# A change to a kernel

A Trainium2 kernel in raw Bass. Each change is traced through the code before it is run; then its result is given, and at the end why.

## The inputs

From the reference program:

~~~python
kernel_name = 'mk_hybrid_d2_jaxref_r8_0ae5a7'
~~~

The reference program's inputs, by name, type and shape:

~~~text
L0_attn_a_x: float32 [1, 2048, 128]
L0_attn_a_W_in: float32 [512, 128]
L0_attn_a_conv_w: float32 [256, 1, 4]
L0_attn_a_conv_b: float32 [256]
L0_attn_a_W_B: float32 [64, 256]
L0_attn_a_W_C: float32 [256, 64]
L0_attn_a_D_param: float32 [256]
L0_attn_a_W_out: float32 [128, 256]
L0_attn_a_ln_gamma: float32 [128]
L0_attn_a_ln_beta: float32 [128]
L0_attn_b_Wq: float32 [128, 128]
L0_attn_b_bq: float32 [128]
L0_attn_b_Wk: float32 [128, 128]
L0_attn_b_bk: float32 [128]
L0_attn_b_Wv: float32 [128, 128]
L0_attn_b_bv: float32 [128]
L0_attn_b_Wo: float32 [128, 128]
L0_attn_b_bo: float32 [128]
L0_attn_b_W1: float32 [128, 512]
L0_attn_b_b1: float32 [512]
L0_attn_b_W2: float32 [512, 128]
L0_attn_b_b2: float32 [128]
L0_attn_b_ln1_w: float32 [128]
L0_attn_b_ln1_b: float32 [128]
L0_attn_b_ln2_w: float32 [128]
L0_attn_b_ln2_b: float32 [128]
L0_ffn_Wr: float32 [128, 9]
L0_ffn_Wg: float32 [9, 128, 352]
L0_ffn_Wu: float32 [9, 128, 352]
L0_ffn_Wd: float32 [9, 352, 128]
L1_attn_a_Wq: float32 [128, 128]
L1_attn_a_Wk: float32 [128, 128]
L1_attn_a_Wv: float32 [128, 128]
L1_attn_a_Wo: float32 [128, 128]
L1_attn_b_bind_key: float32 [128]
L1_attn_b_unbind_key: float32 [128]
L1_attn_b_gate: float32 [1]
L1_attn_b_decay: float32 []
L1_ffn_norm1_w: float32 [128]
L1_ffn_norm2_w: float32 [128]
L1_ffn_wq: float32 [128, 128]
L1_ffn_wk: float32 [128, 128]
L1_ffn_wv: float32 [128, 128]
L1_ffn_wo: float32 [128, 128]
L1_ffn_router_w: float32 [128, 8]
L1_ffn_sh_gate: float32 [128, 256]
L1_ffn_sh_up: float32 [128, 256]
L1_ffn_sh_down: float32 [256, 128]
L1_ffn_e_gate: float32 [8, 128, 256]
L1_ffn_e_up: float32 [8, 128, 256]
L1_ffn_e_down: float32 [8, 256, 128]
~~~

## The kernel

This version passes the check below. Parts that the changes do not touch are left out, as marked.

~~~python
import concourse.bass as bass
from concourse import mybir
from contextlib import ExitStack
fp32 = mybir.dt.float32
bf16 = mybir.dt.bfloat16
u32 = mybir.dt.uint32
ALU = mybir.AluOpType
ACT = mybir.ActivationFunctionType
AX = mybir.AxisListType
P = 128
N_TOK = 2048
D = 128
TILES = N_TOK // P
CHUNK = 512
CHUNKS = N_TOK // CHUNK
TPC = CHUNK // P
HEADS = 16
HD = D // HEADS
# ... lines 19 to 25 left out
PARTS = 3
STACK = PARTS * PARTS * HD
SHIFT_AT = 96
# ... lines 29 to 33 left out
        self.sem = sem
        self.at = 0
    def after(self, n):
        return self.sem, self.at + n
    def passed(self, n):
        self.at = self.at + n
# ... lines 40 to 44 left out
    def sbuf(self, name, shape, dt=fp32):
        return self.ctx.enter_context(self.nc.sbuf_tensor(name, shape, dt))
    def signal(self, name):
        if name not in self.signals:
            self.signals[name] = Signal(self.ctx.enter_context(self.nc.semaphore(name)))
        return self.signals[name]
class Chain:
    def __init__(self, engine, signal):
        self.engine = engine
        self.signal = signal
        self.n = 0
        self.offset = 0
    def mark(self, ins):
        ins.then_inc(self.signal.sem, 1)
        self.n += 1
    def link(self, ins):
        self.mark(ins)
        self.engine.wait_ge(*self.signal.after(self.offset + self.n))
def bank(c, n, width=CHUNK):
    return c.ps[:, n * CHUNK:n * CHUNK + width]
def constants_stage(c):
    nc = c.nc
    built = c.signal("const_built")
    zeroed = c.signal("const_zeroed")
    loaded = c.signal("const_loaded")
    n_loaded = [0]
    n_pool = [0]
    with nc.Block() as block:
        @block.gpsimd
        def _(pool):
            def step(ins):
                ins.then_inc(built.sem, 1)
                n_pool[0] += 1
                pool.wait_ge(*built.after(n_pool[0]))
            def keep(view, width, base, coef, step_, fill):
                step(pool.affine_select(out=view, in_=view, compare_op=ALU.is_ge, fill=fill, base=base,
                                        pattern=[[step_, width]], channel_multiplier=coef))
            step(pool.memset(c.minus_half[:], -0.5))
            step(pool.memset(c.ident[:], 0.0))
            step(pool.affine_select(out=c.ident[:], in_=c.ident[:], compare_op=ALU.not_equal, fill=1.0,
                                    base=0, pattern=[[-1, P]], channel_multiplier=1))
            step(pool.tensor_copy(c.ident16[:], c.ident[:]))
            step(pool.memset(c.flip[:], 0.0))
            for total in (0, D):
                step(pool.affine_select(out=c.flip[:], in_=c.flip[:], compare_op=ALU.not_equal, fill=1.0,
                                        base=-total, pattern=[[1, P]], channel_multiplier=1))
            step(pool.iota(c.expert_ids_i[:], pattern=[[1, 16]], base=0, channel_multiplier=0))
            step(pool.tensor_copy(c.expert_ids[:], c.expert_ids_i[:]))
            for n, back in enumerate((128, 63)):
                for first in (False, True):
                    m = c.mask_q[:, n, 1 if first else 0, :]
                    step(pool.memset(m, 0.0))
                    keep(m, 2 * P, P, 1, -1, MASKED)
                    keep(m, 2 * P, back - P, -1, 1, MASKED)
                    if first:
                        keep(m, 2 * P, -P, 0, 1, MASKED)
                m = c.mask_k[:, n, :]
                step(pool.memset(m, 0.0))
                keep(m, 2 * P, 0, -1, 1, MASKED)
                keep(m, 2 * P, back, 1, -1, MASKED)
        @block.vector
# ... lines 106 to 116 stand in the diff
            def load(dst, src):
                sp.dma_start(dst, src).then_inc(loaded.sem, 16)
                n_loaded[0] += 1
            load(c.x[:], c.i["L0_attn_a_x"].rearrange("b (t p) d -> p (b t) d", p=P))
            for name, dst in c.columns.items():
                for n in range(dst.shape[1]):
                    load(dst[:, n:n + 1], c.i[name][n * P:(n + 1) * P].rearrange("(p o) -> p o", o=1))
            for name, dst in c.rows.items():
                load(dst, c.i[name].partition_broadcast(P))
            load(c.conv_w[:], c.i["L0_attn_a_conv_w"].rearrange("(n p) o k -> p n (o k)", p=P))
            load(c.w_in[:], c.i["L0_attn_a_W_in_T"])
            load(c.w_b[:], c.i["L0_attn_a_W_B_T"].rearrange("(n p) s -> p n s", p=P))
            load(c.w_c[:], c.i["L0_attn_a_W_C_T"])
            load(c.w_out[:], c.i["L0_attn_a_W_out_T"].rearrange("(n p) d -> p n d", p=P))
            load(c.w1[:], c.i["L0_attn_b_W1"])
            load(c.w2[:], c.i["L0_attn_b_W2"].rearrange("(n p) d -> p n d", p=P))
            load(c.router0[:], c.i["L0_ffn_Wr"])
            load(c.router1[:], c.i["L1_ffn_router_w"])
            for n, name in enumerate(c.proj_names):
                load(c.proj[:, n, :], c.i[name])
            for s, name in enumerate(("bind", "unbind")):
                key = c.i[f"L1_attn_b_{name}_key"].rearrange("(o n) -> o n", o=1)
                for half in range(2):
# ... lines 140 to 146 stand in the diff
    eps = RMS_EPS if rms else LN_EPS
    chain_s = c.signal("dve_chain")
    stats_ready = c.signal("norm_stats_ready")
    rstd_ready = c.signal("norm_rstd_ready")
    tile_ready = c.signal("norm_tile_ready")
    bank_ready = c.signal("norm_bank_ready")
    bank_taken = c.signal("norm_bank_taken")
    links = [0]
    with nc.Block() as block:
        @block.vector
        def _(dve):
            chain = Chain(dve, chain_s)
            for t in range(TILES):
                ins = nc.vector.bn_stats(c.bn[:, t, :], src[:, t, :])
            chain.link(ins)
            for t in range(TILES):
                ins = nc.vector.bn_aggr(c.mv[:, t, :], c.bn[:, t, :])
            if rms:
                chain.link(ins)
                chain.link(nc.vector.tensor_tensor(c.mean2[:], c.mv[:, :, 0], c.mv[:, :, 0], ALU.mult))
                ins = nc.vector.tensor_tensor(c.mv[:, :, 1], c.mv[:, :, 1], c.mean2[:], ALU.add)
            ins.then_inc(stats_ready.sem, 1)
            dve.wait_ge(*rstd_ready.after(2))
            for t in range(TILES):
                if rms:
                    ins = nc.vector.tensor_scalar(dst[:, t, :], src[:, t, :], c.rstd[:, t:t + 1], None, ALU.mult)
                else:
                    ins = nc.vector.tensor_scalar(dst[:, t, :], src[:, t, :], c.mv[:, t, 0:1], c.rstd[:, t:t + 1],
                                                  ALU.subtract, ALU.mult)
                ins.then_inc(tile_ready.sem, 1)
            links[0] = chain.n
        @block.gpsimd
        def _(pool):
            pool.wait_ge(*stats_ready.after(1))
            pool.tensor_scalar(c.rstd[:], c.mv[:, :, 1], eps, None, ALU.add).then_inc(rstd_ready.sem, 1)
            pool.wait_ge(*rstd_ready.after(1))
            pool.tensor_tensor(c.rstd[:], c.rstd[:], c.minus_half[:], ALU.pow).then_inc(rstd_ready.sem, 1)
        if transpose:
            @block.tensor
            def _(pe):
                for t in range(TILES):
                    pe.wait_ge(*tile_ready.after(t + 1))
                    out = bank(c, t // TPC)[:, (t % TPC) * P:(t % TPC + 1) * P]
                    ins = nc.tensor.transpose(out, dst[:, t, :], c.ident[:])
                    if t % TPC == TPC - 1:
                        ins.then_inc(bank_ready.sem, 1)
            @block.scalar
            def _(act):
                for b in range(CHUNKS):
                    act.wait_ge(*bank_ready.after(b + 1))
                    out = c.ht[:, b * CHUNK:(b + 1) * CHUNK]
                    if scale is None:
                        nc.scalar.activation(out, bank(c, b), ACT.Copy).then_inc(bank_taken.sem, 1)
                    else:
                        nc.scalar.activation(out, bank(c, b), ACT.Identity, scale=scale,
                                             bias=shift if shift is not None else 0.0).then_inc(bank_taken.sem, 1)
# ... lines 203 to 209 left out
def state_space_stage(c):
# ... lines 211 to 228 left out
    with nc.Block() as block:
        @block.tensor
        def _(pe):
            for b in range(2 * blocks):
                for k in range(CHUNKS):
# ... lines 234 to 236 left out
                    nc.tensor.matmul(bank(c, n % 8), c.w_in[:, b * P:(b + 1) * P],
                                     c.ht[:, k * CHUNK:(k + 1) * CHUNK], start=True, stop=True).then_inc(proj_ready.sem, 1)
            pe.wait_ge(*u_ready.after(blocks))
            pe.wait_ge(*proj_taken.after(4 * blocks * 2))
            for k in range(CHUNKS):
                for b in range(blocks):
                    ins = nc.tensor.matmul(bank(c, k)[0:STATE, :], c.w_b[:, b, :], u[:, b, k * CHUNK:(k + 1) * CHUNK],
# ... lines 244 to 246 left out
            for b in range(blocks):
                for k in range(CHUNKS):
                    nc.tensor.matmul(bank(c, b * CHUNKS + k), c.w_c[:, b * P:(b + 1) * P],
                                     c.state[0:STATE, k * CHUNK:(k + 1) * CHUNK], start=True, stop=True).then_inc(y_ready.sem, 1)
# ... lines 251 to 258 left out
        def _(act):
            for n in range(2 * blocks * CHUNKS):
                b, k = n // CHUNKS, n % CHUNKS
                act.wait_ge(*proj_ready.after(n + 1))
                if b < blocks:
                    out = xin[:, b, k * CHUNK:(k + 1) * CHUNK]
                    nc.scalar.activation(out, bank(c, n % 8), ACT.Copy).then_inc(proj_taken.sem, 1)
                else:
                    out = gate[:, b - blocks, k * CHUNK:(k + 1) * CHUNK]
# ... lines 268 to 271 left out
            for k in range(CHUNKS):
                act.wait_ge(*bu_ready.after(k + 1))
                nc.scalar.activation(c.bu[0:STATE, k * CHUNK:(k + 1) * CHUNK], bank(c, k)[0:STATE, :], ACT.Copy,
                                     scale=0.05).then_inc(bu_taken.sem, 1)
        @block.vector
        def _(dve):
            chain = Chain(dve, chain_s)
            chain.link(nc.vector.memset(c.decay[:], 0.95))
            for b in range(blocks):
# ... lines 281 to 283 left out
                for back in range(1, TAPS):
                    tail = c.conv[:, b, back:N_TOK]
                    ins = nc.vector.scalar_tensor_tensor(tail, xin[:, b, 0:N_TOK - back], c.conv_w[:, b, PAD - back:TAPS - back],
# ... lines 287 to 291 left out
            nc.vector.tensor_tensor_scan(c.state[0:STATE, :], c.decay[0:STATE, 0:1].broadcast_to((STATE, N_TOK)),
                                         c.bu[0:STATE, :], 0.0, ALU.mult, ALU.add).then_inc(state_ready.sem, 1)
            for b in range(blocks):
                for k in range(CHUNKS):
                    part = u[:, b, k * CHUNK:(k + 1) * CHUNK]
# ... lines 297 to 299 left out
                    nc.vector.tensor_tensor(part, part, gate[:, b, k * CHUNK:(k + 1) * CHUNK],
                                            ALU.mult).then_inc(y_taken.sem, 1)
            for k in range(CHUNKS):
                dve.wait_ge(*out_ready.after(k + 1))
                tiles = c.h[:, k * TPC:(k + 1) * TPC, :]
                nc.vector.tensor_tensor(tiles, tiles, bank(c, k).rearrange("p (t d) -> p t d", d=D), ALU.add).then_inc(added.sem, 1)
# ... lines 306 to 318 left out
def add_stage(c, dst, *terms, row=None, scale_row=None):
# ... lines 320 to 322 left out
    def along(r):
        return r.rearrange("p (o d) -> p o d", o=1).broadcast_to((P, TILES, D))
    with nc.Block() as block:
        @block.vector
        def _(dve):
            chain = Chain(dve, chain_s)
            for term in terms:
                if scale_row is not None:
                    chain.link(nc.vector.tensor_tensor(term[:], term[:], along(scale_row), ALU.mult))
                chain.link(nc.vector.tensor_tensor(dst[:], dst[:], term[:], ALU.add))
            if row is not None:
# ... lines 334 to 336 left out
def hologram_stage(c):
# ... lines 338 to 348 left out
    with nc.Block() as block:
        @block.sync
        def _(sp):
            sp.dma_start(c.keys_dram, c.keys_twice[0:2, :]).then_inc(written.sem, 16)
            sp.wait_ge(*written.after(16))
            for s in range(2):
                src = bass.AP(c.keys_dram.tensor, s * 2 * D, [[1, D], [1, D]])
# ... lines 356 to 375 left out
        def _(dve):
# ... lines 377 to 383 left out
            nc.vector.tensor_tensor_scan(c.big[:, 0, :], c.decay[:, 0:1].broadcast_to((P, N_TOK)), c.ht[:], 0.0,
                                         ALU.mult, ALU.add).then_inc(scan_ready.sem, 1)
            for k in range(CHUNKS):
                dve.wait_ge(*out_ready.after(k + 1))
                tiles = c.h[:, k * TPC:(k + 1) * TPC, :]
                nc.vector.tensor_tensor(tiles, tiles, bank(c, 4 + k).rearrange("p (t d) -> p t d", d=D), ALU.add).then_inc(added.sem, 1)
# ... lines 390 to 392 left out
def project_stage(c, w, bq=None, bk=None, bv=None):
# ... lines 394 to 403 left out
    with nc.Block() as block:
        @block.tensor
        def _(pe):
            for n in range(2):
                for k in range(CHUNKS):
                    nc.tensor.matmul(bank(c, n * CHUNKS + k), c.proj[:, w + n, :], c.ht[:, k * CHUNK:(k + 1) * CHUNK],
# ... lines 410 to 415 left out
                if t % TPC == TPC - 1:
                    ins.then_inc(v_ready.sem, 1)
        @block.scalar
        def _(act):
            for n, (b, taken) in enumerate(((bq, q_taken), (bk, k_taken))):
                for k in range(CHUNKS):
                    act.wait_ge(*qk_ready.after(n * CHUNKS + k + 1))
                    nc.scalar.activation(c.big[:, n, k * CHUNK:(k + 1) * CHUNK], bank(c, n * CHUNKS + k), ACT.Identity,
                                         bias=b if b is not None else 0.0).then_inc(taken.sem, 1)
            for k in range(CHUNKS):
                act.wait_ge(*v_ready.after(k + 1))
                nc.scalar.activation(c.v[:, k * TPC:(k + 1) * TPC, :].rearrange("p t d -> p (t d)"), bank(c, k),
                                     ACT.Copy).then_inc(v_taken.sem, 1)
        def split(engine, e, n, k, split_done):
            cols = slice(k * CHUNK, (k + 1) * CHUNK)
            x, part = c.big[:, n, cols], c.parts[:, n, :, cols]
            for s in range(2):
                engine.tensor_copy(part[:, s, :], x).then_inc(split_done.sem, 1)
                e.wait_ge(*split_done.after(SPLIT_STEPS * k + 2 * s + 1))
                engine.tensor_tensor(x, x, part[:, s, :], ALU.subtract).then_inc(split_done.sem, 1)
                e.wait_ge(*split_done.after(SPLIT_STEPS * k + 2 * s + 2))
            engine.tensor_copy(part[:, 2, :], x).then_inc(split_done.sem, 1)
        @block.vector
        def _(dve):
            for k in range(CHUNKS):
                dve.wait_ge(*q_taken.after(k + 1))
                split(nc.vector, dve, 0, k, q_split)
            if bv is not None:
                dve.wait_ge(*v_taken.after(CHUNKS))
                nc.vector.tensor_tensor(c.v[:], c.v[:], bv.rearrange("p (o d) -> p o d", o=1).broadcast_to((P, TILES, D)),
                                        ALU.add)
        @block.gpsimd
        def _(pool):
            for k in range(CHUNKS):
                pool.wait_ge(*k_taken.after(k + 1))
                split(nc.gpsimd, pool, 1, k, k_split)
        @block.sync
        def _(sp):
            for k in range(CHUNKS):
                cols = slice(k * CHUNK, (k + 1) * CHUNK)
                for n, ready in enumerate((q_split, k_split)):
                    sp.wait_ge(*ready.after(SPLIT_STEPS * (k + 1)))
                    sp.dma_start(c.parts_dram[n, :, :, cols].rearrange("s p n -> p s n"), c.parts[:, n, :, cols])\
                        .then_inc(stored.sem, 16)
            sp.wait_ge(*stored.after(2 * CHUNKS * 16))
    qk_ready.passed(2 * CHUNKS)
    q_taken.passed(CHUNKS)
    k_taken.passed(CHUNKS)
    v_ready.passed(CHUNKS)
    v_taken.passed(CHUNKS)
    q_split.passed(CHUNKS * SPLIT_STEPS)
    k_split.passed(CHUNKS * SPLIT_STEPS)
    stored.passed(2 * CHUNKS * 16)
# ... lines 469 to 478 stand in the diff
    exp_done = c.signal("head_exp_done")
    pv_done = c.signal("head_pv_done")
    out_taken = c.signal("head_out_taken")
    out_stored = [c.signal(f"head_out_stored_{p}") for p in range(2)]
    small = c.signal("head_small_steps")
    full = window is None
    scale = float(HD) ** -0.5
    MAX_UNITS = TILES * CHUNKS if full else TILES // 2
    EXP_UNITS = TILES * N_TOK // UNIT if full else TILES * 2 * P // UNIT
# ... lines 488 to 493 stand in the diff
        def max_unit(w):
            out = bank(c, 4 + w % 2)
            if w >= 2:
                pe.wait_ge(*max_taken.after(s * MAX_UNITS + (w - 1)))
            elif type(s) is not int or s > 0:
# ... lines 499 to 505 stand in the diff
                    t = 2 * w + j
# ... lines 507 to 519 stand in the diff
            at = 2 * (u % 2)
            if full:
                kb, half = u // 2, u % 2
                for j in range(2):
                    col = half * UNIT + j * CHUNK
                    ins = nc.tensor.matmul(bank(c, at + j), k_[:, kb * P:(kb + 1) * P], q[:, col:col + CHUNK],
                                           start=True, stop=True)
            else:
                for j in range(4):
                    kb = 4 * u + j
                    width = 2 * P if kb < TILES - 1 else P
                    out = c.ps[:, at * CHUNK + j * 2 * P:at * CHUNK + j * 2 * P + width]
                    nc.tensor.matmul(out, c.ident16[:], c.mask_k[:, window, 0:width], start=True, stop=False)
                    ins = nc.tensor.matmul(out, k_[:, kb * P:(kb + 1) * P], q[:, kb * P:kb * P + width], start=False, stop=True)
            ins.then_inc(st_ready.sem, 1)
        def pv_step(kb):
            v = c.v_head[:, 1 - p]
            for g in range(4):
                out = c.ps[OUT_ROWS * g:OUT_ROWS * (g + 1), 6 * CHUNK:7 * CHUNK]
                unit = c.prob[:, (2 * kb + g // 2) % P_UNITS, (g % 2) * CHUNK:(g % 2 + 1) * CHUNK]
                ins = nc.tensor.matmul(out, v[:, kb, :], unit, start=(kb == 0), stop=(kb == TILES - 1), skip_group_check=True)
            ins.then_inc(pv_done.sem, 1)
        def pv_window():
            v = c.v_head[:, 1 - p]
            half = EXP_UNITS * (1 - p)
            for j in range(TPC):
                if with_max:
                    shift_rows(pe, s, j)
                for own in range(2):
                    for g in range(4):
                        t = TPC * g + j
                        kb = t if own else t - 1
                        if kb < 0:
                            continue
                        col = (kb % 4) * 2 * P + (0 if own else P)
                        first = j == 0 and (own == 0 or t == 0)
                        ins = nc.tensor.matmul(c.ps[OUT_ROWS * g:OUT_ROWS * (g + 1), 6 * CHUNK + j * P:6 * CHUNK + (j + 1) * P],
                                               v[:, kb, :], c.prob[:, half + kb // 4, col:col + P],
                                               start=first, stop=(own == 1), skip_group_check=True)
            ins.then_inc(pv_done.sem, 1)
        w = 0
# ... lines 561 to 567 stand in the diff
                    for half in range(2):
                        if with_max:
                            for _ in range(3 - half):
                                if w < MAX_UNITS:
                                    max_unit(w)
                                    w += 1
                        exp_unit(2 * kb + half)
                        if with_max and kb >= SHIFT_KB:
                            shift_rows(pe, s, 2 * (kb - SHIFT_KB) + half)
                    if kb >= 1:
                        pv_wait(pe, s, kb - 1)
                        pv_step(kb - 1)
                pv_wait(pe, s, TILES - 1)
                pv_step(TILES - 1)
            else:
                for u in range(EXP_UNITS):
                    if with_max:
                        max_unit(2 * u)
                        max_unit(2 * u + 1)
                    exp_unit(u)
                pv_wait(pe, s, 0)
                pv_window()
        else:
            while w < MAX_UNITS:
                max_unit(w)
                w += 1
            for k in range(CHUNKS):
                shift_rows(pe, s, k)
    def shift_rows(pe, s, k):
        if k == 0:
            pe.wait_ge(*small.after((s + 1) * SMALL))
        if k or type(s) is not int or s:
            pe.wait_ge(*shift_taken.after(s * CHUNKS + k))
        for j in range(TPC):
            ins = nc.tensor.matmul(c.ps[SHIFT_AT:SHIFT_AT + PARTS, 7 * CHUNK + j * P:7 * CHUNK + (j + 1) * P],
                                   c.shift[:, :, k * TPC + j], c.ident16[:], start=True, stop=True)
        ins.then_inc(shift_ready.sem, 1)
    def take_shift(act, p, s, k):
        act.wait_ge(*shift_ready.after(s * CHUNKS + k + 1))
        nc.scalar.activation(c.q_exp[SHIFT_AT:SHIFT_AT + PARTS, p, k * CHUNK:(k + 1) * CHUNK],
                             c.ps[SHIFT_AT:SHIFT_AT + PARTS, 7 * CHUNK:8 * CHUNK], ACT.Copy).then_inc(shift_taken.sem, 1)
    def pv_wait(pe, s, kb):
        if kb == 0:
            pe.wait_ge(*v_staged.after(s))
            if type(s) is not int or s > 1:
                pe.wait_ge(*out_taken.after(s - 1))
        units = 2 * (kb + 1) if full else EXP_UNITS
        pe.wait_ge(*exp_done.after((s - 1) * EXP_UNITS + units))
    def step_scalar(act, p, i, with_max, with_exp):
        s = 2 * i + p
        if not with_exp:
            for k in range(CHUNKS):
                take_shift(act, p, s, k)
            return
        for u in range(EXP_UNITS):
            act.wait_ge(*st_ready.after((s - 1) * EXP_UNITS + u + 1))
            if full:
                buf = u % P_UNITS
                if u >= P_UNITS or type(s) is not int or s > 1:
                    act.wait_ge(*pv_done.after((s - 1) * PV_STEPS + (u - P_UNITS) // 2 + 1))
            else:
                buf = EXP_UNITS * (1 - p) + u
                if type(s) is not int or s > 2:
                    act.wait_ge(*pv_done.after(s - 2))
            width = UNIT if full or u < EXP_UNITS - 1 else UNIT - P
            nc.scalar.activation(c.prob[:, buf, 0:width], c.ps[:, 2 * (u % 2) * CHUNK:2 * (u % 2) * CHUNK + width],
                                 ACT.Exp, scale=scale).then_inc(exp_done.sem, 1)
            if full and with_max and u >= 2 * SHIFT_KB:
                take_shift(act, p, s, u - 2 * SHIFT_KB)
        if not full and with_max:
            for k in range(CHUNKS):
                take_shift(act, p, s, k)
    def step_vector(dve, p, i, with_max, with_exp):
        s = 2 * i + p
        if with_max:
            for w in range(MAX_UNITS):
                dve.wait_ge(*max_ready.after(s * MAX_UNITS + w + 1))
                if full:
                    nc.vector.reduce_max(c.mx[:, w // CHUNKS, w % CHUNKS:w % CHUNKS + 1], bank(c, 4 + w % 2), AX.X)\
                        .then_inc(max_taken.sem, 1)
                else:
                    nc.vector.reduce_max(c.mx[:, 2 * w:2 * w + 2, 0], bank(c, 4 + w % 2).rearrange("p (a n) -> p a n", a=2), AX.X)\
                        .then_inc(max_taken.sem, 1)
            dve.wait_ge(*max_taken.after((s + 1) * MAX_UNITS))
            cols = CHUNKS if full else 1
            base = s * SMALL
            nc.vector.tensor_reduce(c.rowmax[:], c.mx[:, :, 0:cols], AX.X, ALU.max, negate=True).then_inc(small.sem, 1)
            dve.wait_ge(*small.after(base + 1))
            if type(s) is not int or s > 0:
                dve.wait_ge(*shift_ready.after(s * CHUNKS))
            for part in range(2):
                nc.vector.tensor_copy(c.shift[:, part, :], c.rowmax[:]).then_inc(small.sem, 1)
                dve.wait_ge(*small.after(base + 2 * part + 2))
                nc.vector.tensor_tensor(c.rowmax[:], c.rowmax[:], c.shift[:, part, :], ALU.subtract).then_inc(small.sem, 1)
                dve.wait_ge(*small.after(base + 2 * part + 3))
            nc.vector.tensor_copy(c.shift[:, 2, :], c.rowmax[:]).then_inc(small.sem, 1)
        if with_exp:
            dve.wait_ge(*pv_done.after(s * PV_STEPS))
            if type(s) is not int or s > 2:
                dve.wait_ge(*out_stored[1 - p].after((i - 1 + p) * 16))
            nc.vector.tensor_copy(c.out_head[:, 1 - p, :], bank(c, 6)).then_inc(out_taken.sem, 1)
    def step_pool(pool, p, i, with_max):
        s = 2 * i + p
        if with_max:
            if type(s) is not int or s > 1:
# ... lines 673 to 691 stand in the diff
        dst = c.out_dram[s - 1] if type(s) is int else c.out_dram[bass.ds(s - 1, 1)].rearrange("o p n -> (o p) n")
        sp.dma_start(dst, c.out_head[:, 1 - p, :]).then_inc(out_stored[1 - p].sem, 16)
    with nc.Block() as block:
        @block.tensor
        def _(pe):
            step_tensor(pe, 0, 0, True, False)
            step_tensor(pe, 1, 0, True, True)
            with pe.Fori(1, HEADS // 2) as i:
                step_tensor(pe, 0, i, True, True)
                step_tensor(pe, 1, i, True, True)
            step_tensor(pe, 0, HEADS // 2, False, True)
        @block.scalar
        def _(act):
            step_scalar(act, 0, 0, True, False)
            step_scalar(act, 1, 0, True, True)
            with act.Fori(1, HEADS // 2) as i:
                step_scalar(act, 0, i, True, True)
                step_scalar(act, 1, i, True, True)
            step_scalar(act, 0, HEADS // 2, False, True)
        @block.vector
        def _(dve):
            step_vector(dve, 0, 0, True, False)
            step_vector(dve, 1, 0, True, True)
            with dve.Fori(1, HEADS // 2) as i:
                step_vector(dve, 0, i, True, True)
                step_vector(dve, 1, i, True, True)
            step_vector(dve, 0, HEADS // 2, False, True)
        @block.gpsimd
        def _(pool):
            step_pool(pool, 0, 0, True)
            step_pool(pool, 1, 0, True)
            with pool.Fori(1, HEADS // 2) as i:
                step_pool(pool, 0, i, True)
                step_pool(pool, 1, i, True)
        @block.sync
# ... lines 727 to 746 stand in the diff
        sig.passed(n)
def output_stage(c, w, dst):
    nc = c.nc
    fetched = c.signal("out_fetched")
    inverse = c.signal("out_inverse")
    ctx_ready = c.signal("out_ctx_ready")
    out_ready = c.signal("out_ready")
    added = c.signal("out_added")
    with nc.Block() as block:
        @block.sync
        def _(sp):
            for k in range(CHUNKS):
                for n in range(2):
                    at = OUT_ROWS * k + n * HD
                    sp.dma_start(c.big[:, n, k * CHUNK:(k + 1) * CHUNK], c.out_dram[:, at:at + HD, :])\
                        .then_inc(fetched.sem, 16)
        @block.vector
        def _(dve):
            dve.wait_ge(*fetched.after(2 * CHUNKS * 16))
            for k in range(CHUNKS):
                num, den = (c.big[:, n, k * CHUNK:(k + 1) * CHUNK] for n in range(2))
                nc.vector.reciprocal(den, den).then_inc(inverse.sem, 1)
                dve.wait_ge(*inverse.after(k + 1))
                nc.vector.tensor_tensor(num, num, den, ALU.mult).then_inc(ctx_ready.sem, 1)
            for k in range(CHUNKS):
                dve.wait_ge(*out_ready.after(k + 1))
                tiles = dst[:, k * TPC:(k + 1) * TPC, :]
                nc.vector.tensor_tensor(tiles, tiles, bank(c, k).rearrange("p (t d) -> p t d", d=D), ALU.add).then_inc(added.sem, 1)
        @block.tensor
        def _(pe):
            for t in range(TILES):
                if t % TPC == 0:
                    pe.wait_ge(*ctx_ready.after(t // TPC + 1))
                ins = nc.tensor.matmul(bank(c, t // TPC)[:, (t % TPC) * P:(t % TPC + 1) * P], c.big[:, 0, t * P:(t + 1) * P],
                                       c.proj[:, w + 3, :], start=True, stop=True)
                if t % TPC == TPC - 1:
                    ins.then_inc(out_ready.sem, 1)
    fetched.passed(2 * CHUNKS * 16)
    inverse.passed(CHUNKS)
    ctx_ready.passed(CHUNKS)
    out_ready.passed(CHUNKS)
    added.passed(CHUNKS)
def feed_forward_stage(c, dst):
    nc = c.nc
    up_ready = c.signal("ff_up_ready")
    act_ready = c.signal("ff_act_ready")
    out_ready = c.signal("ff_out_ready")
    added = c.signal("ff_added")
    blocks = D_FF // P
    with nc.Block() as block:
        @block.tensor
        def _(pe):
            def down(k):
                pe.wait_ge(*act_ready.after(blocks * (k + 1)))
# ... lines 801 to 807 left out
            for k in range(CHUNKS):
                for b in range(blocks):
# ... lines 810 to 812 left out
                    nc.tensor.matmul(bank(c, n % 4), c.w1[:, b * P:(b + 1) * P], c.ht[:, k * CHUNK:(k + 1) * CHUNK],
# ... lines 814 to 827 left out
        def _(dve):
            for k in range(CHUNKS):
                dve.wait_ge(*out_ready.after(k + 1))
                tiles = dst[:, k * TPC:(k + 1) * TPC, :]
                nc.vector.tensor_tensor(tiles, tiles, bank(c, 4 + k % 2).rearrange("p (t d) -> p t d", d=D), ALU.add)\
# ... lines 833 to 902 left out
def experts_stage(c, gate_w, up_w, down_w, inner, last=None):
# ... lines 904 to 913 left out
    whole = inner // P
    LOADS = 3 + (1 if inner % P else 0)
    def load(sp, p, n, src=None):
        if type(n) is not int or n > 1:
            sp.wait_ge(*out_ready.after((n - 1) * CHUNKS))
        if src is None:
            if type(n) is int:
# ... lines 921 to 930 left out
    def expert_tensor(pe, p, i):
        n = 2 * i + p
        pe.wait_ge(*weights_loaded[p].after((i + 1) * LOADS * 16))
        def up(k):
            for j in range(J):
                unit = k * J + j
                b = unit % 2
                if unit >= 2 or type(n) is not int or n > 0:
# ... lines 939 to 941 left out
                nc.tensor.matmul(bank(c, b)[0:m], c.wg[:, p, cols], c.ht[:, k * CHUNK:(k + 1) * CHUNK], start=True, stop=True)
                nc.tensor.matmul(bank(c, 2 + b)[0:m], c.wu[:, p, cols], c.ht[:, k * CHUNK:(k + 1) * CHUNK],
                                 start=True, stop=True).then_inc(pair_ready.sem, 1)
        def down(k):
            pe.wait_ge(*hid_ready.after((n * CHUNKS + k + 1) * J))
            if k >= 2 or type(n) is not int or n > 0:
# ... lines 948 to 960 left out
    def expert_scalar(act, n):
        for k in range(CHUNKS):
            for j in range(J):
# ... lines 964 to 966 left out
                if unit >= 2 or type(n) is not int or n > 0:
                    act.wait_ge(*hid_ready.after(n * CHUNKS * J + unit - 1))
                nc.scalar.activation(c.silu[0:m, unit % 2, :], bank(c, unit % 2)[0:m], ACT.Silu).then_inc(gate_taken.sem, 1)
    def expert_vector(dve, p, n, weighted=True):
# ... lines 971 to 983 left out
        for k in range(CHUNKS):
            for j in range(J):
# ... lines 986 to 988 left out
                if j == 0 and (k >= 2 or type(n) is not int or n > 0):
# ... lines 990 to 995 left out
    def expert_pool(pool, p, n):
        if type(n) is not int or n > 1:
            pool.wait_ge(*out_added.after((n - 1) * CHUNKS))
        src = c.cw[:, n, :] if type(n) is int else c.cw[:, bass.ds(n, 1), :].rearrange("p o t -> p (o t)")
        pool.tensor_copy(c.cw_now[:, p, :], src).then_inc(cw_staged.sem, 1)
    PAIRS = 4
    with nc.Block() as block:
# ... lines 1003 to 1019 left out
        def _(act):
            expert_scalar(act, 0)
            expert_scalar(act, 1)
            with act.Fori(1, PAIRS) as i:
                expert_scalar(act, 2 * i)
                expert_scalar(act, 2 * i + 1)
            expert_scalar(act, 2 * PAIRS)
        @block.vector
        def _(dve):
            expert_vector(dve, 0, 0)
            expert_vector(dve, 1, 1)
            with dve.Fori(1, PAIRS) as i:
                expert_vector(dve, 0, 2 * i)
                expert_vector(dve, 1, 2 * i + 1)
            expert_vector(dve, 0, 2 * PAIRS, weighted=last is None)
        @block.gpsimd
        def _(pool):
            expert_pool(pool, 0, 0)
            expert_pool(pool, 1, 1)
            with pool.Fori(1, PAIRS) as i:
                expert_pool(pool, 0, 2 * i)
                expert_pool(pool, 1, 2 * i + 1)
            if last is None:
                expert_pool(pool, 0, 2 * PAIRS)
    N = 2 * PAIRS + 1
    for p in range(2):
        weights_loaded[p].passed((PAIRS + 1 - p) * LOADS * 16)
    cw_staged.passed(N if last is None else N - 1)
    pair_ready.passed(N * CHUNKS * J)
    gate_taken.passed(N * CHUNKS * J)
    hid_ready.passed(N * CHUNKS * J)
    out_ready.passed(N * CHUNKS)
    out_added.passed(N * CHUNKS)
def store_stage(c, out):
    nc = c.nc
    stored = c.signal("result_stored")
    with nc.Block() as block:
        @block.sync
        def _(sp):
            sp.dma_start(out.rearrange("b (t p) d -> p (b t) d", p=P), c.x[:]).then_inc(stored.sem, 16)
            sp.wait_ge(*stored.after(16))
    stored.passed(16)
PROJ = [f"L0_attn_b_W{x}" for x in "qkvo"] + [f"L1_attn_a_W{x}_T" for x in "qkvo"] + [f"L1_ffn_w{x}" for x in "qkvo"]
def hybrid_stack(nc, i, out, layers="abcdefgh"):
    with ExitStack() as ctx:
        c = Core(nc, ctx)
        c.i = i
        c.x = c.sbuf("x", [P, TILES, D])
        c.h = c.sbuf("h", [P, TILES, D])
        c.n = c.sbuf("n", [P, TILES, D])
        c.ht = c.sbuf("ht", [P, N_TOK])
        c.big = c.sbuf("big", [P, 6, N_TOK])
        scratch = c.sbuf("scratch", [P, 6 * N_TOK], bf16)
        c.conv = scratch[:, 0:4 * N_TOK].bitcast(fp32).rearrange("p (b n) -> p b n", b=2)
# ... lines 1074 to 1084 stand in the diff
        c.mx = c.sbuf("mx", [P, TILES, CHUNKS])
        c.rowmax = c.sbuf("rowmax", [P, TILES])
        c.shift = c.sbuf("shift", [P, PARTS, TILES], bf16)
        c.ident = c.sbuf("ident", [P, P])
        c.ident16 = c.sbuf("ident16", [P, P], bf16)
        c.flip = c.sbuf("flip", [P, P])
        c.mask_q = c.sbuf("mask_q", [P, 2, 2, 2 * P], bf16)
        c.mask_k = c.sbuf("mask_k", [P, 2, 2 * P], bf16)
        c.bn = c.sbuf("bn", [P, TILES, 6])
        c.mv = c.sbuf("mv", [P, TILES, 2])
        c.mean2 = c.sbuf("mean2", [P, TILES])
        c.rstd = c.sbuf("rstd", [P, TILES])
        c.minus_half = c.sbuf("minus_half", [P, TILES])
        c.expert_ids_i = c.sbuf("expert_ids_i", [P, 16], mybir.dt.int32)
        c.expert_ids = c.sbuf("expert_ids", [P, 16])
        c.ids_wide = lambda e: c.expert_ids[:, 0:e].rearrange("p (o e) -> p o e", o=1).broadcast_to((P, TILES, e))
        c.logits = c.sbuf("logits", [P, TILES, 16])
        c.probs = c.sbuf("probs", [P, TILES, 16])
        c.pick = c.sbuf("pick", [P, TILES, 16])
        c.top = c.sbuf("top", [P, TILES, 8])
        c.top_i = c.sbuf("top_i", [P, TILES, 8], u32)
        c.top_f = c.sbuf("top_f", [P, TILES, 2])
        c.top_gap = c.sbuf("top_gap", [P, TILES])
        c.total = c.sbuf("total", [P, TILES])
        c.second = c.sbuf("second", [P, TILES])
        c.cw = c.sbuf("cw", [P, 9, TILES])
        c.cw_now = c.sbuf("cw_now", [P, 2, TILES])
        c.wg = c.sbuf("wg", [P, 2, 352])
        c.wu = c.sbuf("wu", [P, 2, 352])
        c.wd = c.sbuf("wd", [P, 2, 3, D])
        c.silu = c.sbuf("silu", [P, 2, CHUNK])
        c.hid = c.sbuf("hid", [P, 2, 4, CHUNK])
        c.conv_w = c.sbuf("conv_w", [P, 2, TAPS])
        c.w_in = c.sbuf("w_in", [P, 2 * INNER])
        c.w_b = c.sbuf("w_b", [P, 2, STATE])
        c.w_c = c.sbuf("w_c", [STATE, INNER])
        c.w_out = c.sbuf("w_out", [P, 2, D])
        c.w1 = c.sbuf("w1", [P, D_FF])
        c.w2 = c.sbuf("w2", [P, D_FF // P, D])
        c.router0 = c.sbuf("router0", [P, 9])
        c.router1 = c.sbuf("router1", [P, 8])
        c.proj_names = PROJ
        c.proj = c.sbuf("proj", [P, len(PROJ), D])
        c.keys_twice = c.sbuf("keys_twice", [2, 2 * D])
        c.circ = c.sbuf("circ", [P, 2, D])
        c.circ_a = c.sbuf("circ_a", [P, D])
        c.circ_b = c.sbuf("circ_b", [P, D])
        c.columns = {name: c.sbuf("col_" + name, [P, n])[:] for name, n in (
            ("L0_attn_a_conv_b", 2), ("L0_attn_a_D_param", 2), ("L0_attn_b_bq", 1), ("L0_attn_b_bk", 1),
            ("L0_attn_b_ln1_w", 1), ("L0_attn_b_ln1_b", 1), ("L0_attn_b_ln2_w", 1), ("L0_attn_b_ln2_b", 1),
            ("L0_attn_b_b1", 4), ("L1_ffn_norm1_w", 1), ("L1_ffn_norm2_w", 1))}
        c.rows = {name: c.sbuf("row_" + name, [P, n])[:] for name, n in (
            ("L0_attn_a_ln_gamma", D), ("L0_attn_a_ln_beta", D), ("L0_attn_b_bv", D), ("L0_attn_b_bo", D),
            ("L0_attn_b_b2", D), ("L1_attn_b_decay", 1), ("L1_attn_b_gate", 1))}
        c.ps = ctx.enter_context(nc.psum_tensor("ps", [P, 8 * CHUNK], fp32))
        c.parts_dram = nc.dram_tensor("parts_dram", (2, 3, D, N_TOK), bf16).ap()
        c.out_dram = nc.dram_tensor("out_dram", (HEADS, P, CHUNK), fp32).ap()
        c.keys_dram = nc.dram_tensor("keys_dram", (2, 2 * D), fp32).ap()
# ... lines 1143 to 1192 left out
def kernel(**inputs):
# ... lines 1194 to 1206 left out
    out = nc.dram_tensor("out_0_dram", (1, N_TOK, D), fp32, kind="ExternalOutput").ap()
# ... lines 1208 to 1210 left out
~~~

## The check

Each version is built for the chip and then run in the instruction-level simulator with its race detector on. The run must end, and the outputs must be finite and agree with the reference within bounds. A version can fail by a data race, a semaphore race, a deadlock, NaN or inf, wrong values, a read of memory that it has not written, or a refusal by the build. The simulator fills memory that was never written with NaN and refuses most reads of bytes that still belong to an earlier tile.

## Change 1, to the kernel above

~~~diff
--- before.py
+++ after.py
@@ -106,11 +106,12 @@
         def _(dve):
             nc.vector.memset(c.q_max[:], 0.0).then_inc(zeroed.sem, 1)
             nc.vector.memset(c.q_exp[:], 0.0).then_inc(zeroed.sem, 1)
-            nc.vector.memset(c.k_st[:], 0.0).then_inc(zeroed.sem, 1)
-            dve.wait_ge(*zeroed.after(3))
-            nc.vector.memset(c.k_st[SHIFT_AT:P], 1.0).then_inc(zeroed.sem, 1)
+            nc.vector.memset(c.k_max[:], 0.0).then_inc(zeroed.sem, 1)
+            nc.vector.memset(c.k_exp[:], 0.0).then_inc(zeroed.sem, 1)
+            dve.wait_ge(*zeroed.after(4))
+            nc.vector.memset(c.k_exp[SHIFT_AT:P], 1.0).then_inc(zeroed.sem, 1)
             nc.vector.memset(c.v_head[:], 0.0).then_inc(zeroed.sem, 1)
-            dve.wait_ge(*zeroed.after(5))
+            dve.wait_ge(*zeroed.after(6))
             nc.vector.memset(c.v_head[:, :, :, HD:2 * HD], 1.0).then_inc(zeroed.sem, 1)
         @block.sync
         def _(sp):
@@ -140,7 +141,7 @@
                     load(c.keys_twice[s:s + 1, half * D:(half + 1) * D], key)
             sp.wait_ge(*loaded.after(16 * n_loaded[0]))
     built.passed(n_pool[0])
-    zeroed.passed(6)
+    zeroed.passed(7)
     loaded.passed(16 * n_loaded[0])
 def norm_stage(c, src, dst, rms=False, transpose=False, scale=None, shift=None, add=None):
     nc = c.nc
@@ -469,10 +470,10 @@
 def heads_stage(c, window=None):
     nc = c.nc
     stack_loaded = [c.signal(f"head_stack_loaded_{p}") for p in range(2)]
+    stack_copied = [c.signal(f"head_stack_copied_{p}") for p in range(2)]
     v_staged = c.signal("head_v_staged")
     max_ready = c.signal("head_max_scores_ready")
     max_taken = c.signal("head_max_scores_taken")
-    q_copied = c.signal("head_q_copied")
     shift_ready = c.signal("head_shift_rows_ready")
     shift_taken = c.signal("head_shift_rows_taken")
     st_ready = c.signal("head_scores_ready")
@@ -488,6 +489,7 @@
     PV_STEPS = TILES if full else 1
     SHIFT_KB = TILES - 2
     LOADS = 2 * PARTS
+    COPIES = 2
     SMALL = 6
     def step_tensor(pe, p, i, with_max, with_exp):
         s = 2 * i + p
@@ -499,7 +501,7 @@
                 pe.wait_ge(*max_taken.after(s * MAX_UNITS + (w - 1)))
             if full:
                 t, k = w // CHUNKS, w % CHUNKS
-                ins = nc.tensor.matmul(out, c.q_max[:, p, t * P:(t + 1) * P], c.k_st[:, p, k * CHUNK:(k + 1) * CHUNK],
+                ins = nc.tensor.matmul(out, c.q_max[:, p, t * P:(t + 1) * P], c.k_max[:, p, k * CHUNK:(k + 1) * CHUNK],
                                        start=True, stop=True)
             else:
                 for j in range(2):
@@ -507,13 +509,13 @@
                     half = out[:, j * 2 * P:(j + 1) * 2 * P]
                     nc.tensor.matmul(half, c.ident16[:], c.mask_q[:, window, 1 if t == 0 else 0, :], start=True, stop=False)
                     if t == 0:
-                        ins = nc.tensor.matmul(half[:, P:2 * P], c.q_max[:, p, 0:P], c.k_st[:, p, 0:P], start=False, stop=True)
+                        ins = nc.tensor.matmul(half[:, P:2 * P], c.q_max[:, p, 0:P], c.k_max[:, p, 0:P], start=False, stop=True)
                     else:
-                        ins = nc.tensor.matmul(half, c.q_max[:, p, t * P:(t + 1) * P], c.k_st[:, p, (t - 1) * P:(t + 1) * P],
+                        ins = nc.tensor.matmul(half, c.q_max[:, p, t * P:(t + 1) * P], c.k_max[:, p, (t - 1) * P:(t + 1) * P],
                                                start=False, stop=True)
             ins.then_inc(max_ready.sem, 1)
         def exp_unit(u):
-            q, k_ = c.q_exp[:, 1 - p], c.k_st[:, 1 - p]
+            q, k_ = c.q_exp[:, 1 - p], c.k_exp[:, 1 - p]
             done = (s - 1) * EXP_UNITS + (u - 1)
             if u >= 2 or type(s) is not int or s > 1:
                 pe.wait_ge(*exp_done.after(done))
@@ -561,7 +563,7 @@
         if with_max:
             pe.wait_ge(*stack_loaded[p].after((i + 1) * LOADS * 16))
         if with_exp:
-            pe.wait_ge(*q_copied.after(s))
+            pe.wait_ge(*stack_copied[1 - p].after((i + p) * COPIES * 16))
             pe.wait_ge(*shift_taken.after(s * CHUNKS))
             if full:
                 for kb in range(TILES):
@@ -673,19 +675,25 @@
                 pool.wait_ge(*pv_done.after((s - 1) * PV_STEPS))
             pool.tensor_copy(c.v_head[:, p, :, 0:HD], c.v[:, :, bass.ds(s * HD, HD)] if type(s) is not int else
                              c.v[:, :, s * HD:(s + 1) * HD]).then_inc(v_staged.sem, 1)
-            pool.wait_ge(*stack_loaded[p].after((i + 1) * LOADS * 16))
-            pool.tensor_copy(c.q_exp[0:STACK, p, :], c.q_max[0:STACK, p, :]).then_inc(q_copied.sem, 1)
     def load_stacks(sp, p, i):
         s = 2 * i + p
         if type(s) is not int or s > 1:
-            sp.wait_ge(*pv_done.after((s - 1) * PV_STEPS))
+            sp.wait_ge(*max_ready.after((s - 1) * MAX_UNITS))
+            sp.wait_ge(*stack_copied[p].after(i * COPIES * 16))
         rows = slice(s * HD, (s + 1) * HD) if type(s) is int else bass.ds(s * HD, HD)
         q, k = (c.parts_dram[n, :, rows, :] for n in range(2))
         for a in range(PARTS):
             group = slice(a * PARTS * HD, (a + 1) * PARTS * HD)
             same = q[a:a + 1].broadcast_to((PARTS, HD, N_TOK))
             sp.dma_start(c.q_max[group, p, :], same).then_inc(stack_loaded[p].sem, 16)
-            sp.dma_start(c.k_st[group, p, :], k).then_inc(stack_loaded[p].sem, 16)
+            sp.dma_start(c.k_max[group, p, :], k).then_inc(stack_loaded[p].sem, 16)
+    def copy_stacks(sp, p, i):
+        s = 2 * i + p
+        if type(s) is not int or s > 1:
+            sp.wait_ge(*pv_done.after((s - 1) * PV_STEPS))
+        sp.wait_ge(*stack_loaded[p].after((i + 1) * LOADS * 16))
+        sp.dma_start(c.q_exp[0:STACK, p, :], c.q_max[0:STACK, p, :]).then_inc(stack_copied[p].sem, 16)
+        sp.dma_start(c.k_exp[0:STACK, p, :], c.k_max[0:STACK, p, :]).then_inc(stack_copied[p].sem, 16)
     def store_out(sp, p, i):
         s = 2 * i + p
         sp.wait_ge(*out_taken.after(s))
@@ -727,20 +735,25 @@
         def _(sp):
             load_stacks(sp, 0, 0)
             load_stacks(sp, 1, 0)
-            store_out(sp, 1, 0)
+            copy_stacks(sp, 0, 0)
             with sp.Fori(1, HEADS // 2) as i:
                 load_stacks(sp, 0, i)
+                copy_stacks(sp, 1, i - 1)
+                store_out(sp, 1, i - 1)
+                load_stacks(sp, 1, i)
+                copy_stacks(sp, 0, i)
                 store_out(sp, 0, i)
-                load_stacks(sp, 1, i)
-                store_out(sp, 1, i)
+            copy_stacks(sp, 1, HEADS // 2 - 1)
+            store_out(sp, 1, HEADS // 2 - 1)
             store_out(sp, 0, HEADS // 2)
             for p in range(2):
                 sp.wait_ge(*out_stored[p].after(HEADS // 2 * 16))
     for p in range(2):
         stack_loaded[p].passed(HEADS // 2 * LOADS * 16)
+        stack_copied[p].passed(HEADS // 2 * COPIES * 16)
         out_stored[p].passed(HEADS // 2 * 16)
     for sig, n in ((v_staged, HEADS), (max_ready, HEADS * MAX_UNITS),
-                   (max_taken, HEADS * MAX_UNITS), (q_copied, HEADS), (shift_ready, HEADS * CHUNKS),
+                   (max_taken, HEADS * MAX_UNITS), (shift_ready, HEADS * CHUNKS),
                    (shift_taken, HEADS * CHUNKS), (small, HEADS * SMALL),
                    (st_ready, HEADS * EXP_UNITS),
                    (exp_done, HEADS * EXP_UNITS), (pv_done, HEADS * PV_STEPS), (out_taken, HEADS)):
@@ -1074,11 +1087,12 @@
         c.bu = c.conv[:, 0, :]
         c.state = c.conv[:, 1, :]
         c.decay = c.sbuf("decay", [P, 1])
-        c.v = c.sbuf("v", [P, TILES, D])
+        c.v = c.n
         c.parts = scratch[:, :].rearrange("p (a s n) -> p a s n", a=2, s=3)
         c.q_max = c.sbuf("q_max", [P, 2, N_TOK], bf16)
         c.q_exp = c.sbuf("q_exp", [P, 2, N_TOK], bf16)
-        c.k_st = c.sbuf("k_st", [P, 2, N_TOK], bf16)
+        c.k_max = c.sbuf("k_max", [P, 2, N_TOK], bf16)
+        c.k_exp = c.sbuf("k_exp", [P, 2, N_TOK], bf16)
         c.v_head = c.sbuf("v_head", [P, 2, TILES, OUT_ROWS])
         c.prob = c.big[:, 2:6, :].rearrange("p a (b n) -> p (a b) n", n=UNIT)
         c.out_head = c.sbuf("out_head", [P, 2, CHUNK])
~~~

### Trace

1. Hunks in order.
 - Constants: `k_st` zeroing becomes `k_max` and `k_exp`; waits on `zeroed` become 4 and 6; ones go to `k_exp[SHIFT_AT:P]`; `passed(7)`.
 - Heads signals: `q_copied` goes, `stack_copied[0..1]` arrives, `COPIES = 2`.
 - PE: max matmuls read `k_max`, exp matmuls read `k_exp`, and the exp wait is on `stack_copied[1 - p]`.
 - Pool: loses its `stack_loaded` wait and the copy into `q_exp`.
 - SP: `load_stacks` gets new waits, `copy_stacks` is added, the program order changes.
 - Bookkeeping of `passed`.
 - Allocation: `c.v = c.n`; `k_max`, `k_exp` replace `k_st`.

2. Constants. Increments: `q_max` 1, `q_exp` 2, `k_max` 3, `k_exp` 4. Wait 4, then ones on partitions 96 to 127 (5), `v_head` zero (6), wait 6, ones columns (7). `passed(7)` agrees. Each overlapping rewrite follows a wait for every earlier memset.

3. Operand contents. `STACK` is 3*3*8 = 72. DMAs fill rows 0 to 71 of `q_max` and `k_max`; rows 72 to 127 stay zero, so max scores carry no shift. In `q_exp`, rows 0 to 71 come from the copy, 96 to 98 from `take_shift`, and the rest are zero. `k_exp` has ones at 96 to 127, so the shift rows are summed in. Copies never touch rows 96 and up. No byte is read unwritten.

4. Index of the PE wait. Step s = 2i+p exponentiates head s-1 in slot 1-p. For s=1 (p=1, i=0) the wait is 1*32: head 0's two copies. For s=2 (p=0, i=1) it is 32 on slot 1: head 1. For s=9 (p=1, i=4) it is 160 on slot 0: heads 0, 2, 4, 6, 8. For s=16 (p=0, i=8) it is 256 on slot 1: head 15, the eighth. The threshold is always the full count of the copies wanted.

5. Can a later copy supply part of that count? The next copy into the same slot is head s+1, and it waits `pv_done.after(s * PV_STEPS)`, which needs head s-1's PV. PE issues that after passing the wait. So no later copy is in flight at the wait. The Trainium skill's DMA page says only the full increment of 16 means landed, and that two DMAs sharing a semaphore are unsafe for intermediate values; here both DMAs of the pair are needed together, so the sum is unambiguous.

6. Overwriting `q_exp` and `k_exp`. Copy of head s waits `pv_done` (s-1)*PV_STEPS, covering heads 0 to s-2. The previous user of the slot is head s-2. Its PV needs `exp_done`, which needs `st_ready`, so its score matmuls have finished. Head 1's copy in the loop uses i-1 = 0, s = 1, giving a wait of 0, right for a fresh slot. The copy's source is guarded by `stack_loaded[p].after((i + 1) * LOADS * 16)`: head 1 waits for 96, all six loads of slot 1.

7. Overwriting `q_max` and `k_max`. Load of head s no longer waits for PV. Its two readers are the max matmuls of head s-2 and the copy of head s-2. The first is closed by `max_ready.after((s - 1) * MAX_UNITS)`: for s=2, 64 units in the full mode, all of head 0; matmuls complete in program order. The second is closed by `stack_copied[p].after(i * COPIES * 16)`: for s=2, 32, head 0's copies; for s=15 (i=7), 224, seven pairs. Exactly i pairs have been issued on SP by then, because copy 0 of i precedes load 0 of i+1, and copy 1 of i-1 precedes load 1 of i.
 For `stack_loaded`, could the next load's increments meet PE's earlier wait? The next load in the slot requires head s-2's max scores, issued after that wait, so no.

8. SP order and deadlock. The sequence is load 0, load 1, copy 0; then for i=1: load 2, copy 1, store s=1, load 3, copy 2, store s=2. In general: load(s), copy(s-1), store(s-1).
 Does load(s) wait on something queued behind it? It needs PE step s-2's max units, which need load(s-2) and, interleaved, the exp of head s-3 with copy(s-3); all are earlier on SP. Copy(s-1) needs PV of head s-3, in step s-2: the same inputs. Store(s-1) needs `out_taken` s-1, from step s-1: load(s-1), copy(s-2), both earlier.
 The vector engine's `out_stored` wait in step s needs store(s-2), which precedes store(s-1). The tail issues copy 15 (wait: heads 0 to 13), store 15, store 16; step 15 needs load 15 and copy 14, both in iteration i=7. No cycle.

9. Stores. In-loop `store_out(sp, 1, i - 1)` gives s = 1, 3, ..., 13 and `store_out(sp, 0, i)` gives 2, ..., 14; the tail gives 15 and 16. Sixteen stores, eight per slot, agreeing with `passed(HEADS // 2 * 16)`. `bass.ds(s - 1, 1)` at i=1 is row 0, in bounds.

10. Removed pool lines. Pool still waits `pv_done` (s-1)*PV_STEPS before rewriting `v_head[:, p]`; the removed `stack_loaded` wait guarded only the `q_exp` copy, which now has its own. `q_copied` has no remaining printed user.

11. Shift rows. `take_shift` of head s writes slot p rows 96 to 98 after `shift_ready`; the exp matmuls of head s-2 ended in step s-1, earlier on PE. The exp wait on `shift_taken.after(s * CHUNKS)` stays.

12. `c.v = c.n`. Shape [P, 16, 128] fp32 serves both. Project writes `c.v` from banks; its printed matmuls use `c.ht`, and heads read `c.v` in a later block. Does a later stage need the normalized `c.n` after projection? The layer sequence (1143 to 1192) and the V matmul (410 to 415) are left out. What is printed shows `scale` and `shift` applied on the way into `c.ht`, and queries and keys taken from `c.ht`, so no printed line reads `c.n` as a residual.

13. Space and legality. `v` frees 16*128*4 = 8192 bytes per partition; the extra K buffer adds 2*2048*2 = 8192. Net zero. The copies are plain bf16 SBUF-to-SBUF DMAs from SP, no cast, 72 partitions: legal.

14. Weighing. The riskiest new access is the early load into `q_max`/`k_max`, closed by the `max_ready` and `stack_copied` waits. The aliased `v` rests partly on unprinted lines but nothing printed contradicts it. The forecast is a pass.

Verdict before the run: it passes the check (chance of passing: 88 in 100).

### Result

The version passed the check.

## Why change 1 passed

A near version failed with a data race:

~~~text
RaceCondition: Single-core race (core 0)
WRITE(q_max) without proper synchronization with prior op READ(q_max) that updates head_stack_copied_0 to 16, but this WRITE only waited on head_stack_copied_0 >= 0. Both are SDMA packets (numbered per (queue, engine) ring, over the whole run, in the order their producers registered them): prior is packets on HWDGE queue of SP (qSPDynamicHW) engines 0,1,2,3,4,5,6,7,8,9,10,11 (#105 on engine 0); current is packets on HWDGE queue of SP (qSPDynamicHW) engines 0,1,2 (#107 on engine 0): the two DMAs spray these bytes over their engines differently (or the simulator does not know which engine moves  [cut]
[cut]
~~~

From that version to this one:

~~~diff
--- before.py
+++ after.py
@@ -680,4 +680,5 @@
         if type(s) is not int or s > 1:
             sp.wait_ge(*max_ready.after((s - 1) * MAX_UNITS))
+            sp.wait_ge(*stack_copied[p].after(i * COPIES * 16))
         rows = slice(s * HD, (s + 1) * HD) if type(s) is int else bass.ds(s * HD, HD)
         q, k = (c.parts_dram[n, :, rows, :] for n in range(2))
~~~

The place where this could break most easily is the early reload of `q_max` and `k_max`. `load_stacks` no longer waits for `pv_done`, so two readers of the slot must be waited for: the max matmuls of head s-2 and the copy of head s-2 into `q_exp` and `k_exp`. `sp.wait_ge(*max_ready.after((s - 1) * MAX_UNITS))` covers the first, and `sp.wait_ge(*stack_copied[p].after(i * COPIES * 16))` the second. For head 2 (p=0, i=1) the latter waits for 32, both copies of head 0, and SP has issued exactly that pair by then.

The near version lacks only this second line. Its message names a READ of `q_max` that raises `head_stack_copied_0` to 16, which is the first copy of slot 0, and a WRITE of `q_max` that waited only for 0. That is likely the load for head 2. Both DMAs sit on SP's queue, and the message says they spread the bytes over different engines (12 and 3). The rule comes from the Trainium skill's DMA page: one queue does not order DMAs, and the ordering available is the full completion count. The message agrees. `k_max` has the same exposure there; no run names it.

On a chip. No chip run of this version is shown, and a pass in the simulator leaves that open.

The trace in hindsight. Step 7 decided it: it names the copy of head s-2 as the second reader and closes it with the `stack_copied` wait, 32 at s=2 and 224 at s=15, both of which recount correctly. The near run fails when exactly that wait is missing, and step 14 ranked this access riskiest.



Step 12 rested on left-out lines: the V matmul and the layer order are not printed, so that no one needs the old `c.n` was open. The pass settles it for the simulator, along with the deadlock question of step 8.

To carry over. When a DMA copy out of a buffer replaces a compute copy and the buffer's reload is allowed earlier, check that the reload waits for the full completion count of that copy as well as for the compute readers. Order on the same DMA queue does not stand in for that wait when the two DMAs spread the bytes over different engines, as here.
